# A change to a kernel

A Trainium2 kernel in raw Bass for eight cores. Each change is traced through the code before it is run; then its result is given, and at the end why.

## The inputs

From the reference program:

~~~python
kernel_name = 'mk_seq_preln_d1_jaxref_1024_d74f6b'
def setup_inputs(seed: int = 0):
    np.random.seed(seed)
    _w = jnp.asarray
    def _L0_attn_setup():
        import math
        import jax, jax.numpy as jnp
        import numpy as np
        HEADS = 16
        REL_WINDOW = 128
        key = jax.random.key(seed)
        k1, k2, k3, k4, k5 = jax.random.split(key, 5)
        b, s, d = (2, 2048, 1024)
        hd = d // HEADS
        R = 2 * REL_WINDOW + 1
        return {'x': jax.random.normal(k1, (b, s, d), dtype=jnp.float32), 'Wqkv': jax.random.normal(k2, (3 * d, d), dtype=jnp.float32) * (1.0 / math.sqrt(d)), 'bqkv': jax.random.normal(k3, (3 * d,), dtype=jnp.float32) * 0.02, 'Wr': jax.random.normal(k4, (R, hd), dtype=jnp.float32) * (1.0 / math.sqrt(hd)), 'br': jax.random.normal(k5, (R,), dtype=jnp.float32) * 0.02}
    _L0_attn_in = _L0_attn_setup()
    def _L0_ffn_setup():
        import jax, jax.numpy as jnp
        import numpy as np
        H_DIM, E_DIM = (1024, 512)
        N_SHARED, N_ROUTED, TOP_K = (2, 16, 4)
        B, S = (4, 2048)
        key = jax.random.key(seed)
        ks = jax.random.split(key, 6)
        sc = 1.0 / np.sqrt(H_DIM)
        ec = 1.0 / np.sqrt(E_DIM)
        return {'x': jax.random.normal(ks[0], (B, S, H_DIM), dtype=jnp.float32), 'shared_up': jax.random.uniform(ks[1], (N_SHARED, E_DIM, H_DIM), jnp.float32, -sc, sc), 'shared_down': jax.random.uniform(ks[2], (N_SHARED, H_DIM, E_DIM), jnp.float32, -ec, ec), 'routed_up': jax.random.uniform(ks[3], (N_ROUTED, E_DIM, H_DIM), jnp.float32, -sc, sc), 'routed_down': jax.random.uniform(ks[4], (N_ROUTED, H_DIM, E_DIM), jnp.float32, -ec, ec), 'router_w': jax.random.uniform(ks[5], (N_ROUTED, H_DIM), jnp.float32, -sc, sc)}
    _L0_ffn_in = _L0_ffn_setup()
    _d = {
        "L0_attn_x": _L0_attn_in["x"],
        "L0_attn_Wqkv": _L0_attn_in["Wqkv"],
        "L0_attn_bqkv": _L0_attn_in["bqkv"],
        "L0_attn_Wr": _L0_attn_in["Wr"],
        "L0_attn_br": _L0_attn_in["br"],
        "L0_ffn_shared_up": _L0_ffn_in["shared_up"],
        "L0_ffn_shared_down": _L0_ffn_in["shared_down"],
        "L0_ffn_routed_up": _L0_ffn_in["routed_up"],
        "L0_ffn_routed_down": _L0_ffn_in["routed_down"],
        "L0_ffn_router_w": _L0_ffn_in["router_w"],
    }
    _x0 = _d["L0_attn_x"]
    _d["L0_attn_x"] = jax.random.normal(jax.random.fold_in(jax.random.key(seed), 1), (4, 4096, 1024), dtype=_x0.dtype)
    del _x0
    return _d
~~~

## The kernel

This version passes the check below. Parts that the changes do not touch are left out, as marked.

~~~python
import contextlib
import numpy as np
import ml_dtypes
import concourse.bass as bass
import concourse.mybir as mybir
from concourse.bass_utils import run_bass_kernel_spmd
F32 = mybir.dt.float32
BF16 = mybir.dt.bfloat16
AF = mybir.ActivationFunctionType
ALU = mybir.AluOpType
AX = mybir.AxisListType
BF = ml_dtypes.bfloat16
H, HD, D, S, NQ = 16, 64, 1024, 4096, 2048
NKC, NQT, NE, ED = 32, 16, 18, 512
NG = 32
EPS = 1e-5
MSLACK = 24.0
VR, VL, VO, VB = 0, 1, 2, 3
# ... lines 19 to 24 stand in the diff
        qt = qblk * 4 + j
        if band_piece(kc, qt) is not None:
            v = VB
        elif kc >= 16:
            v = VO
        else:
            v = VR if kc > qt else VL
# ... lines 32 to 36 left out
def build_program():
    nc = bass.Bass("TRN2", target_bir_lowering=False)
    es = contextlib.ExitStack()
    din = lambda n, s, dt=F32: nc.dram_tensor(n, s, dt, kind="ExternalInput")
    xT = din("xT", [D, S])
    wqT = din("wqT", [D, D]); wkT = din("wkT", [D, D]); wvT = din("wvT", [D, D])
    bq_i = din("bq", [128, 8]); bk_i = din("bk", [128, 8])
    bv_row = din("bv_row", [1, D])
    wrpadT = din("wrpadT", [64, 512]); brpad_i = din("brpad", [1, 512])
    wedge_i = din("wedge", [128, 8, 64]); bedge_i = din("bedge", [64, 1])
    hsel_i = din("hsel", [128, 8, 64], BF16)
    wupT = din("wupT", [NE, D, ED]); wdnT = din("wdnT", [NE, ED, D])
    wrtT = din("wrtT", [D, 16])
# ... lines 50 to 52 left out
    out_d = nc.dram_tensor("out", [D, NQ], F32, kind="ExternalOutput")
    k_hbm = nc.dram_tensor("k_hbm", [8, 128, S], BF16)
    q_hbm = nc.dram_tensor("q_hbm", [8, 128, NQ], BF16)
    v_hbm = nc.dram_tensor("v_hbm", [NKC, 128, D], BF16)
    e_hbm = nc.dram_tensor("e_hbm", [2, 64, NQ], BF16)
    rp_hbm = nc.dram_tensor("rp_hbm", [2, 8, 128, 512], BF16)
    gate_hbm = nc.dram_tensor("gate_hbm", [16, 1024], BF16)
    sbt = lambda n, s, dt: es.enter_context(nc.sbuf_tensor(n, s, dt))
    x_own = sbt("x_own", [128, 16384], F32)
    big1 = sbt("big1", [128, 24576], BF16)
    f32s = sbt("f32s", [128, 8192], F32)
    big3 = sbt("big3", [128, 8192], BF16)
    f32c = sbt("f32c", [128, 4096], F32)
    bfc = sbt("bfc", [128, 4096], BF16)
# ... lines 67 to 72 stand in the diff
    wedge = sbt("wedge_sb", [128, 512], BF16)
    hsel = sbt("hsel_sb", [128, 512], BF16)
    bedge = sbt("bedge_sb", [128, 1], F32)
    bq_sb = sbt("bq_sb", [128, 8], F32)
    bk8_sb = sbt("bk8_sb", [128, 8], F32)
    bVbc = sbt("bVbc", [128, 1024], BF16)
    wraug = sbt("wraug", [128, 512], BF16)
# ... lines 80 to 98 stand in the diff
             for hh in range(2)] for b in range(2)]
    vaug = [F32S_B[:, b * 6144:(b + 1) * 6144] for b in range(2)]
    rpsb = F32S_B[:, 12288:16384]
    pos = [big3[:, b * 3072:(b + 1) * 3072] for b in range(2)]
    pch = [bfc[:, i * 1024:(i + 1) * 1024] for i in range(4)]
# ... lines 104 to 107 left out
    xln2 = big1[:, 0:8192]
    act = big1[:, 8192:12288]
    wup = [big1[:, 12288:16384], big1[:, 16384:20480]]
    wdn = [big1[:, 20480:24576], big3[:, 0:4096]]
    wrt_sb = big3[:, 4096:4224]
    acc = f32s
    grow = bfc[0:1, 0:1024]
    gateT = bfc[0:16, 1024:2048]
    sqP3 = bfc[:, 2048:2560]
    SP = [es.enter_context(nc.psum_tensor("SP0", [128, 1024], F32)),
          es.enter_context(nc.psum_tensor("SP1", [128, 1024], F32))]
    OA = es.enter_context(nc.psum_tensor("OA", [128, 512], F32))
    OB = es.enter_context(nc.psum_tensor("OB", [128, 512], F32))
    PP = [es.enter_context(nc.psum_tensor("PP0", [128, 512], F32)),
          es.enter_context(nc.psum_tensor("PP1", [128, 512], F32))]
    OO = [OA, OB]
    VP = SP[0]
    NRM = SP[1][0:64, 0:512]
# ... lines 126 to 142 stand in the diff
    d_wrt, d_gst, d_row, d_out = sems("d_wrt d_gst d_row d_out")
    d_we = sems("d_we0 d_we1")
    s_c2, t_su, v_su, s_sq2, t_sq2, v_ex, v_v2, s_r2, v_r2, t_b2, v_b2, v_x2 = sems(
        "s_c2 t_su v_su s_sq2 t_sq2 v_ex v_v2 s_r2 v_r2 t_b2 v_b2 v_x2")
# ... lines 147 to 170 stand in the diff
        E.dma_start(out=bass.AP(rp_hbm, b * 8 * 128 * 512,
                                [[512, 128], [128 * 512, 8], [1, 512]]),
                    in_=rpsb.rearrange("p (n r) -> p n r", n=8)).then_inc(d_rpw, 16)
        E.wait_ge(d_rpw, 16 * (g + 1))
        E.dma_start(out=pos[b].rearrange("p (n k) -> p n k", n=8),
                    in_=bass.AP(rp_hbm, b * 8 * 128 * 512 + 128,
# ... lines 177 to 182 stand in the diff
                       (bq_sb[:, :], bq_i.ap()), (bk8_sb[:, :], bk_i.ap()),
                       (f32c[0:1, 2048:3072], bv_row.ap()),
# ... lines 185 to 193 stand in the diff
                hbm = k_hbm if j < 8 else q_hbm
# ... lines 195 to 217 stand in the diff
            if th:
                E.wait_ge(d_row, 256)
# ... lines 220 to 227 left out
            for c in range(8):
                E.wait_ge(v_o, th * 8 + c + 1)
                E.dma_start(out=out_d.ap()[c * 128:(c + 1) * 128,
# ... lines 231 to 288 stand in the diff
            E.dma_start(out=wrt_sb[:, c * 16:(c + 1) * 16],
                        in_=wrtT.ap()[c * 128:(c + 1) * 128, :]).then_inc(d_wrt, 16)
# ... lines 291 to 304 left out
    def mm(E, dst, lhsT, rhs, start, stop):
        return E.matmul(dst, lhsT, rhs, start=start, stop=stop, skip_group_check=True)
    def tensor_norms(E, s_i, j):
        g = pr_base[s_i] + j
        fc = j % 8
        E.wait_ge(v_sqp, g + 1)
        if j == 0 and s_i:
            if s_i <= 4:
                E.wait_ge(s_nq, s_i)
            else:
                E.wait_ge(v_nk, s_i)
        if j == 8:
# ... lines 317 to 326 stand in the diff
            E.wait_ge(v_rp, n - 1)
        j = r % 4
        mm(E, PP[n % 2][:, :],
# ... lines 330 to 336 stand in the diff
            k_t = kaug[(g // 4) % 2][hh][0:66, kc * 128:(kc + 1) * 128]
            bank = SP[c % 2][:, hh * 512:(hh + 1) * 512]
            for lo, hi, v in spans:
                r = mm(E, bank[:, lo * 128:hi * 128], k_t,
                       qaug[b][hh][0:66, v * 512 + lo * 128:v * 512 + hi * 128],
                       True, v != VB)
                if v == VB:
                    for j in range(lo, hi):
                        col = (hh * 4 + j) * 384 + band_piece(kc, qblk * 4 + j) * 128
                        r = mm(E, bank[:, j * 128:(j + 1) * 128], pos[b][:, col:col + 128],
# ... lines 347 to 359 stand in the diff
        for jp in range(2):
            mm(E, VP[:, jp * 512:(jp + 1) * 512], ones_bf[0:1, :],
               rowbf[0:1, jp * 512:(jp + 1) * 512], True, True)
        mm(E, PP[0][0:64, :], ones_bf[0:1, 0:64], rowbf[0:1, 1024:1536], True, True)
# ... lines 364 to 429 stand in the diff
            if qblk == 3 and kc == 16:
                E.wait_ge(v_patch, 2 * ch + 2)
# ... lines 432 to 442 stand in the diff
            tensor_pv(E, c)
        for th in range(2):
            E.wait_ge(s_c2, th + 1)
            for h2 in range(2):
# ... lines 447 to 449 left out
                for c in range(8):
                    r = mm(E, OA[0:1, :], ones_bf[:, 0:1],
# ... lines 452 to 456 left out
                for c in range(8):
                    E.wait_ge(s_sq2, k * 8 + c + 1)
                    mm(E, OB[0:1, :], ones_bf[:, 0:1], sqP3[:, :],
                       c == 0, c == 7).then_inc(t_sq2, 1)
            E.wait_ge(v_r2, th + 1)
            for h2 in range(2):
                if h2:
                    E.wait_ge(v_b2, th * 2 + h2)
                mm(E, OA[:, :], ones_bf[0:1, :],
# ... lines 466 to 484 left out
            for e in range(NE):
# ... lines 486 to 498 left out
                for u in range(8):
                    ec, jp = u // 2, u % 2
# ... lines 501 to 504 left out
                    for dc in range(8):
                        r = mm(E, PP[u % 2][:, :],
                               wup[we][:, dc * 512 + ec * 128:dc * 512 + (ec + 1) * 128],
                               xln2[:, dc * 1024 + jp * 512:dc * 1024 + (jp + 1) * 512],
                               dc == 0, dc == 7)
# ... lines 510 to 513 left out
                for d in range(16):
                    hc, jp = d // 2, d % 2
                    if d >= 2:
                        E.wait_ge(v_d, n * 16 + d - 1)
                    for ec in range(4):
                        r = mm(E, PP[d % 2][:, :],
                               wdn[we][:, ec * 1024 + hc * 128:ec * 1024 + (hc + 1) * 128],
                               act[:, ec * 1024 + jp * 512:ec * 1024 + (jp + 1) * 512],
                               ec == 0, ec == 3)
                    r.then_inc(t_d, 1)
    def vector_rp(E, g):
        for r in range(8):
            n = g * 8 + r
            E.wait_ge(t_rp, n + 1)
            if r == 0 and g:
                E.wait_ge(d_rpw, 16 * g)
            E.tensor_copy(rpsb[:, r * 512:(r + 1) * 512], PP[n % 2][:, :]).then_inc(v_rp, 1)
        if g % 4 in (0, 3):
            j, p, ecol, col = (0, 0, 384, 0) if g % 4 == 0 else (3, 2, 128, 1)
            E.drain()
            for hh in range(2):
                E.tensor_copy(scal[:, 24 + hh:25 + hh],
                              rpsb[:, (hh * 4 + j) * 512 + ecol:(hh * 4 + j) * 512 + ecol + 1])
            E.drain()
            E.wait_ge(d_pos[g % 2], 16 * (g // 2 + 1))
            for hh in range(2):
                at = (hh * 4 + j) * 384 + p * 128
                E.tensor_scalar(ptmp, pos[g % 2][:, at:at + 128], scal[:, 24 + hh:25 + hh],
                                nbr[:, col:col + 1], ALU.subtract, ALU.mult)
                E.drain()
                E.tensor_scalar(pos[g % 2][:, at:at + 128], ptmp, scal[:, 24 + hh:25 + hh],
# ... lines 545 to 553 stand in the diff
        E.tensor_copy(rowbf[0:1, 1024:1536], f32c[0:1, 3072:3584])
# ... lines 555 to 561 stand in the diff
        E.tensor_copy(bVbc[:, :], VP[:, 0:1024])
        E.tensor_copy(f32c[0:64, 0:512], PP[0][0:64, :])
        E.reduce_max(scal[0:64, 0:1], PP[1][0:64, 128:385], axis=AX.X)
        E.drain().then_inc(v_mx, 1)
        E.tensor_scalar(f32c[0:64, 512:1024], f32c[0:64, 0:512], -1.0, None, ALU.mult)
        E.drain()
        E.tensor_max(f32c[0:64, 512:1024], f32c[0:64, 512:1024], f32c[0:64, 0:512])
        E.drain()
        E.reduce_max(scal[0:64, 3:4], f32c[0:64, 640:897], axis=AX.X)
# ... lines 571 to 644 stand in the diff
            E.wait_ge(t_pv, NKC * (g + 1))
            E.tensor_copy(osb[0], OA[:, :]).then_inc(v_oa, 1)
            E.tensor_copy(osb[1], OB[:, :]).then_inc(v_ob, 1)
            E.drain()
            E.reciprocal(rec[0:64, :], osb[0][64:128, :])
            E.reciprocal(rec[64:128, :], osb[1][0:64, :])
            E.drain()
            E.tensor_mul(onm[0:64, :], osb[0][0:64, :], rec[0:64, :])
# ... lines 653 to 659 stand in the diff
        W0, W1, W2, KEEP = rw[:, 0:16], rw[:, 16:32], rw[:, 32:48], rw[:, 48:64]
        MX, SM = rw[:, 64:65], rw[:, 65:66]
        for th in range(2):
            toff = th * 1024
            for h2 in range(2):
                k = th * 2 + h2
                E.wait_ge(t_su, k + 1)
                E.tensor_scalar(f32c[0:1, 2048 + h2 * 512:2560 + h2 * 512], OA[0:1, :],
                                1.0 / 1024, None, ALU.mult).then_inc(v_su, 1)
                E.wait_ge(t_sq2, (k + 1) * 8)
                E.tensor_scalar(f32c[0:1, 3072 + h2 * 512:3584 + h2 * 512], OB[0:1, :],
                                1.0 / 1024, None, ALU.mult).then_inc(v_ex, 1)
# ... lines 672 to 678 left out
            E.tensor_scalar(EX2, EX2, 1.0, EPS, ALU.mult, ALU.add)
            E.drain()
            E.reciprocal(f32c[0:1, 1024:2048], EX2)
# ... lines 682 to 697 left out
            for tc in range(8):
# ... lines 699 to 736 left out
                E.tensor_copy(gateT[:, tc * 128:(tc + 1) * 128],
                              OA[0:16, 0:128]).then_inc(v_gt, 1)
            for e in range(NE):
                n = th * NE + e
                if e >= 2:
                    r_i = th * 16 + e - 2
                    E.wait_ge(t_gb, r_i + 1)
                    for u in range(8):
                        ec, jp = u // 2, u % 2
                        E.wait_ge(s_u, n * 8 + u + 1)
                        E.tensor_mul(act[:, ec * 1024 + jp * 512:ec * 1024 + (jp + 1) * 512],
                                     f32c[:, jp * 512:(jp + 1) * 512],
                                     OO[jp][:, :]).then_inc(v_ac, 1)
                for d in range(16):
                    hc, jp = d // 2, d % 2
                    dst = acc[:, hc * 1024 + jp * 512:hc * 1024 + (jp + 1) * 512]
                    E.wait_ge(t_d, n * 16 + d + 1)
                    if e == 0:
                        E.tensor_copy(dst, PP[d % 2][:, :]).then_inc(v_d, 1)
                    else:
                        E.tensor_add(dst, dst, PP[d % 2][:, :]).then_inc(v_d, 1)
            E.drain()
            for c in range(8):
                if th * 8 + c:
                    E.wait_ge(d_out, 16 * (th * 8 + c))
# ... lines 762 to 794 stand in the diff
                    E.wait_ge(t_nrm, g - 3)
                if g == 0:
# ... lines 797 to 805 stand in the diff
            E.wait_ge(t_qk, c + 1)
            if c >= 4:
                E.wait_ge(t_pv, c - 3)
            E.activation(pch[c % 4], SP[c % 2][:, :], AF.Exp).then_inc(s_exp, 1)
        for th in range(2):
            toff = th * 1024
            if th == 0:
                E.wait_ge(v_epf, NG)
                E.wait_ge(t_pv, NG * NKC)
            else:
                E.wait_ge(t_d, 16 * NE)
            for c in range(8):
                E.copy(xln2[:, c * 1024:(c + 1) * 1024],
                       x_own[:, c * 2048 + toff:c * 2048 + toff + 1024])
            E.drain().then_inc(s_c2, 1)
            for h2 in range(2):
                k = th * 2 + h2
                for c in range(8):
                    if k * 8 + c:
                        E.wait_ge(t_sq2, k * 8 + c)
                    E.square(sqP3[:, :], xln2[:, c * 1024 + h2 * 512:c * 1024 + h2 * 512 + 512]
                             ).then_inc(s_sq2, 1)
            E.wait_ge(v_v2, th + 1)
            E.sqrt(f32c[0:1, 0:1024], f32c[0:1, 1024:2048]).then_inc(s_r2, 1)
# ... lines 830 to 833 left out
            for e in range(NE):
                n = th * NE + e
                for u in range(8):
                    ec, jp = u // 2, u % 2
# ... lines 838 to 856 left out
def _prep_core_inputs(inputs, c):
# ... lines 858 to 860 left out
    if key not in _CACHE:
        Wqkv = np.asarray(inputs["L0_attn_Wqkv"]).reshape(16, 3, 64, 1024)
        WQ = Wqkv[:, 0].reshape(1024, 1024)
        WK = Wqkv[:, 1].reshape(1024, 1024)
        WV = Wqkv[:, 2].reshape(1024, 1024)
# ... lines 866 to 874 left out
        hsel = np.zeros((128, 8, 64), np.float32)
        for fc in range(8):
# ... lines 877 to 890 left out
        _CACHE[key] = dict(
            wqT=np.ascontiguousarray(WQ.T), wkT=np.ascontiguousarray(WK.T),
            wvT=np.ascontiguousarray(WV.T),
# ... lines 894 to 897 left out
            hsel=hsel.astype(BF), WrT=WrT, br=br,
# ... lines 899 to 903 left out
    bedge = np.zeros((64, 1), np.float32)
# ... lines 905 to 913 left out
    d.update(xT=xTc, wedge=wedge, bedge=bedge, nbr=nbr)
# ... lines 915 to 929 left out
~~~

## The check

Each version is built for the chip and then run in the instruction-level simulator with its race detector on. The run must end, and the outputs must be finite and agree with the reference within bounds. A version can fail by a data race, a semaphore race, a deadlock, NaN or inf, wrong values, a read of memory that it has not written, or a refusal by the build. The simulator fills memory that was never written with NaN and refuses most reads of bytes that still belong to an earlier tile.

## Change 1, to the kernel above

~~~diff
--- before.py
+++ after.py
@@ -19,6 +19,10 @@
 def band_piece(kc, qt):
     p = (kc if kc != 31 else -1) - qt + 1
     return p if 0 <= p < 3 else None
+def kc_at(c):
+    return (4 * (c // NKC % 4) + 5 + c % NKC) % NKC
+def rp_step(g):
+    return 2 if g == 0 else (g - 1) * NKC + 12
 def q_spans(qblk, kc):
     out = []
     for j in range(4):
@@ -67,6 +71,7 @@
     edgt = sbt("edgt", [128, 2048], F32)
     rw = sbt("rw", [128, 80], F32)
     ones_bf = sbt("ones_bf", [128, 128], BF16)
+    mean_bf = sbt("mean_bf", [128, 128], BF16)
     iden_bf = sbt("iden_bf", [128, 128], BF16)
     iota_sb = sbt("iota_sb", [128, 16], F32)
     nbr = sbt("nbr_sb", [128, 2], F32)
@@ -80,19 +85,23 @@
     scal = sbt("scal", [128, 32], F32)
     scb = sbt("scb", [128, 32], BF16)
     rowbf = sbt("rowbf", [128, 2048], BF16)
+    X_B = bass.AP(x_own, 0, [[16384, 128], [1, 16384]]).bitcast(BF16)
+    B1_F = bass.AP(big1, 0, [[24576, 128], [1, 24576]]).bitcast(F32)
+    F32S_B = bass.AP(f32s, 0, [[8192, 128], [1, 8192]]).bitcast(BF16)
+    wq, wk, wv = [X_B[:, i * 8192:(i + 1) * 8192] for i in range(3)]
+    xslab = [x_own[:, 12288:16384], B1_F[:, 4096:8192]]
+    xlnsl = [big3[:, 0:4096], big3[:, 4096:8192], big1[:, 0:4096]]
     T1 = f32c[:, 0:1024]
     T2 = f32c[:, 1024:2048]
-    BC1 = f32c[:, 512:1024]
-    BC2 = f32c[:, 1024:1536]
+    BC1 = f32c[:, 1024:1536]
+    BC2 = f32c[:, 1536:2048]
     sqn = f32c[0:64, 2048:4096]
     edg = edgt[0:64, :]
-    xslab = [f32s[:, 0:4096], f32s[:, 4096:8192]]
-    xlnsl = [big3[:, 0:4096], big3[:, 4096:8192]]
     kst = [bfc[:, i * 512:(i + 1) * 512] for i in range(4)]
-    sqr = [bfc[:, 2048 + i * 512:2560 + i * 512] for i in range(2)]
-    vstage = bfc[:, 3072:4096]
-    ebf = big3[0:64, 0:4096]
-    F32S_B = bass.AP(f32s, 0, [[8192, 128], [1, 8192]]).bitcast(BF16)
+    sqr = [bfc[:, 2048 + i * 512:2560 + i * 512] for i in range(4)]
+    vstage = [F32S_B[:, 6144 + i * 1024:7168 + i * 1024] for i in range(2)]
+    xsq = [F32S_B[:, 8192 + i * 512:8704 + i * 512] for i in range(2)]
+    ebf = F32S_B[0:64, 8192:12288]
     kaug = [[big1[:, (b * 2 + hh) * 4096:(b * 2 + hh + 1) * 4096] for hh in range(2)]
             for b in range(2)]
     qaug = [[big1[:, 16384 + (b * 2 + hh) * 2048:16384 + (b * 2 + hh + 1) * 2048]
@@ -126,17 +135,21 @@
     EDP = SP[1][0:64, 512:1024]
     def sems(names):
         return [es.enter_context(nc.semaphore(n)) for n in names.split()]
-    d_const, d_w, d_br, d_xo, d_vst, d_e = sems("d_const d_w d_br d_xo d_vst d_e")
+    d_const, d_w, d_wk, d_wq, d_wv, d_br, d_xo, d_e = sems(
+        "d_const d_w d_wk d_wq d_wv d_br d_xo d_e")
     d_x = sems("d_x0 d_x1")
+    d_vst = sems("d_vst0 d_vst1")
     d_kst = sems("d_kst0 d_kst1 d_kst2 d_kst3")
-    v_rows0, t_bc0, v_bc0, v_wr2, v_mx, s_sq0, v_c2b, p_ones = sems(
-        "v_rows0 t_bc0 v_bc0 v_wr2 v_mx s_sq0 v_c2b p_ones")
-    s_cast, s_sq, t_sq, v_var, s_rs, v_row, t_bc, v_bcc, v_xln = sems(
-        "s_cast s_sq t_sq v_var s_rs v_row t_bc v_bcc v_xln")
+    v_rows0, t_bc0, v_bc0, v_wr2, v_mx, s_sq0, p_ones = sems(
+        "v_rows0 t_bc0 v_bc0 v_wr2 v_mx s_sq0 p_ones")
+    s_cast, s_sq, t_sq, v_st, v_var, s_rs, v_xln = sems(
+        "s_cast s_sq t_sq v_st v_var s_rs v_xln")
     t_pr, s_pr, t_v, v_v, v_sqp, t_nrm, v_nk, s_nq, v_ed, v_km, s_km, v_e = sems(
         "t_pr s_pr t_v v_v v_sqp t_nrm v_nk s_nq v_ed v_km s_km v_e")
-    d_kv = sems("d_kv0 d_kv1")
+    d_k = sems("d_k0 d_k1")
+    d_v = sems("d_v0 d_v1")
     d_q = sems("d_q0 d_q1")
+    d_er = sems("d_er0 d_er1")
     d_pos = sems("d_pos0 d_pos1")
     d_rpw, t_rp, v_rp, v_patch = sems("d_rpw t_rp v_rp v_patch")
     t_qk, s_exp, t_pv, v_oa, v_ob, v_epf = sems("t_qk s_exp t_pv v_oa v_ob v_epf")
@@ -147,24 +160,33 @@
     t_lg, v_lg, s_ex, v_g, t_g, v_gt = sems("t_lg v_lg s_ex v_g t_g v_gt")
     t_gb, t_u, s_u, v_ac, t_d, v_d, v_o = sems("t_gb t_u s_u v_ac t_d v_d v_o")
     pr_base = [16 * s if s < 4 else 64 + 8 * (s - 4) for s in range(9)]
-    MUr = f32c[0:1, 1536:2048]
-    VARr = f32c[0:1, 0:512]
-    MSQ = f32c[0:1, 512:1024]
-    INVr = f32c[0:1, 1024:1536]
     MUB = f32c[:, 2048:3072]
     IVB = f32c[:, 3072:4096]
     MU2 = f32c[0:1, 2048:3072]
     EX2 = f32c[0:1, 3072:4096]
-    def sync_q_loads(E, g):
+    def sync_x(E, s_i):
+        E.dma_start(out=xslab[s_i % 2].rearrange("p (c q) -> p c q", c=8),
+                    in_=bass.AP(xT, s_i * 512, [[S, 128], [128 * S, 8], [1, 512]])
+                    ).then_inc(d_x[s_i % 2], 16)
+    def sync_q_rows(E, g):
         b, ch, q0 = g % 2, g // 4, (g % 4) * 512
         for hh in range(2):
             E.dma_start(out=qaug[b][hh][0:64, :].rearrange("p (v q) -> p v q", v=4),
                         in_=bass.AP(q_hbm, (ch * 128 + hh * 64) * NQ + q0,
                                     [[NQ, 64], [0, 4], [1, 512]])).then_inc(d_q[b], 16)
+    def sync_e_store(E, blk):
+        E.wait_ge(v_e, blk + 1)
+        E.dma_start(out=bass.AP(e_hbm, blk * 512, [[NQ, 64], [64 * NQ, 2], [1, 512]]),
+                    in_=ebf.rearrange("p (n q) -> p n q", n=2)[:, :, blk * 512:(blk + 1) * 512]
+                    ).then_inc(d_e, 16)
+    def sync_e_rows(E, g):
+        b, ch, q0 = g % 2, g // 4, (g % 4) * 512
+        E.wait_ge(d_e, 16 * min(g + 1, 4))
+        for hh in range(2):
             E.dma_start(out=qaug[b][hh][64:66, :].rearrange("p (v q) -> p v q", v=4),
                         in_=bass.AP(e_hbm, (ch * 2 + hh) * NQ + q0,
                                     [[64 * NQ, 2], [16 * NQ, 4], [1, 512]])
-                        ).then_inc(d_q[b], 16)
+                        ).then_inc(d_er[b], 16)
     def sync_pos(E, g):
         b = g % 2
         E.wait_ge(v_rp, 8 * (g + 1))
@@ -177,6 +199,7 @@
                                 [[511, 128], [128 * 512, 8], [1, 384]])
                     ).then_inc(d_pos[b], 16)
     def sync_program(E):
+        sync_x(E, 0)
         for dst, s in ((iden_bf[:, :], iden_i.ap()), (iota_sb[:, :], iota_i.ap()),
                        (nbr[:, :], nbr_i.ap()),
                        (hsel[:, :].rearrange("p (f c) -> p f c", f=8), hsel_i.ap()),
@@ -185,9 +208,12 @@
                        (bedge[0:64, :], bedge_i.ap()),
                        (f32c[0:1, 3072:3584], brpad_i.ap())):
             E.dma_start(out=dst, in_=s).then_inc(d_const, 16)
+        sync_x(E, 1)
         E.wait_ge(v_rows0, 1)
         E.dma_start(out=wraug[66:67, :], in_=rowbf[0:1, 1024:1536]).then_inc(d_br, 16)
         E.dma_start(out=wraug[67:68, :], in_=rowbf[0:1, 1536:2048]).then_inc(d_br, 16)
+        E.wait_ge(v_xln, 1)
+        sync_x(E, 2)
         for s_i in range(8):
             for j in range(pr_base[s_i + 1] - pr_base[s_i]):
                 g = pr_base[s_i] + j
@@ -195,23 +221,39 @@
                 E.wait_ge(s_pr, g + 1)
                 E.dma_start(out=hbm.ap()[j % 8, :, s_i * 512:(s_i + 1) * 512],
                             in_=kst[g % 4]).then_inc(d_kst[g % 4], 16)
+            if s_i == 1:
+                E.wait_ge(d_kst[0], 16 * 3)
+                E.wait_ge(p_ones, 1)
+                sync_q_rows(E, 0)
             for tc in range(4):
                 kc = s_i * 4 + tc
-                E.wait_ge(v_v, kc + 1)
-                E.dma_start(out=v_hbm.ap()[kc], in_=vstage).then_inc(d_vst, 16)
-        E.wait_ge(v_e, 1)
-        E.dma_start(out=bass.AP(e_hbm, 0, [[NQ, 64], [64 * NQ, 2], [1, NQ]]),
-                    in_=ebf.rearrange("p (n q) -> p n q", n=2)).then_inc(d_e, 16)
-        E.wait_ge(d_e, 16)
+                if s_i == 7 and tc == 2:
+                    sync_e_store(E, 0)
+                E.wait_ge(v_v, 2 * kc + 2)
+                E.dma_start(out=v_hbm.ap()[kc], in_=vstage[kc % 2]).then_inc(d_vst[kc % 2], 16)
+                if tc == 2 and s_i + 3 < 8:
+                    E.wait_ge(v_xln, s_i + 2)
+                    sync_x(E, s_i + 3)
+                if s_i == 7 and tc == 2:
+                    sync_e_rows(E, 0)
+        E.wait_ge(d_kst[0], 16 * 7)
+        sync_q_rows(E, 1)
+        sync_e_store(E, 1)
+        E.wait_ge(t_v, 64)
+        for c in range(8):
+            E.dma_start(out=x_own[:, c * 2048:(c + 1) * 2048],
+                        in_=xT.ap()[c * 128:(c + 1) * 128, 0:2048]).then_inc(d_xo, 16)
+        sync_e_rows(E, 1)
+        sync_e_store(E, 2)
+        sync_e_store(E, 3)
+        sync_pos(E, 0)
+        sync_pos(E, 1)
         for i in range(4):
             E.wait_ge(d_kst[i], 16 * 24)
-        E.wait_ge(p_ones, 1)
-        sync_q_loads(E, 0)
-        sync_pos(E, 0)
-        for g in range(NG - 1):
-            if g:
-                E.wait_ge(t_qk, NKC * g)
-            sync_q_loads(E, g + 1)
+        for g in range(1, NG - 1):
+            E.wait_ge(t_qk, NKC * g)
+            sync_q_rows(E, g + 1)
+            sync_e_rows(E, g + 1)
             sync_pos(E, g + 1)
         for th in range(2):
             E.wait_ge(v_gt, 8 * (th + 1))
@@ -231,58 +273,53 @@
                                            th * 1024:(th + 1) * 1024],
                             in_=T2).then_inc(d_out, 16)
         E.wait_ge(d_out, 256)
-    def gpsimd_pair_loads(E, ch):
-        b = ch % 2
-        if ch >= 2:
-            E.wait_ge(t_pv, 4 * NKC * (ch - 1))
-        va = vaug[b].rearrange("p (k c) -> p k c", c=192)
+    def gpsimd_k_load(E, ch):
         for hh in range(2):
-            E.dma_start(out=kaug[b][hh][0:64, :],
-                        in_=k_hbm.ap()[ch, hh * 64:(hh + 1) * 64, :]).then_inc(d_kv[b], 16)
-            E.dma_start(out=va[:, :, hh * 128:hh * 128 + 64],
-                        in_=bass.AP(v_hbm, ch * 128 + hh * 64,
-                                    [[D, 128], [128 * D, NKC], [1, 64]])
-                        ).then_inc(d_kv[b], 16)
+            E.dma_start(out=kaug[ch % 2][hh][0:64, :],
+                        in_=k_hbm.ap()[ch, hh * 64:(hh + 1) * 64, :]).then_inc(d_k[ch % 2], 16)
+    def gpsimd_v_load(E, ch, lo, hi):
+        va = vaug[ch % 2].rearrange("p (k c) -> p k c", c=192)
+        for hh in range(2):
+            E.dma_start(out=va[:, lo:hi, hh * 128:hh * 128 + 64],
+                        in_=bass.AP(v_hbm, lo * 128 * D + ch * 128 + hh * 64,
+                                    [[D, 128], [128 * D, hi - lo], [1, 64]])
+                        ).then_inc(d_v[ch % 2], 16)
     def gpsimd_program(E):
         E.dma_start(out=wraug[0:64, :], in_=wrpadT.ap()).then_inc(d_w, 16)
         E.dma_start(out=wedge[:, :].rearrange("p (f c) -> p f c", f=8),
                     in_=wedge_i.ap()).then_inc(d_w, 16)
-        for c in range(8):
-            E.dma_start(out=big1[:, c * 1024:(c + 1) * 1024],
-                        in_=wqT.ap()[c * 128:(c + 1) * 128, :]).then_inc(d_w, 16)
-            E.dma_start(out=big1[:, 8192 + c * 1024:8192 + (c + 1) * 1024],
-                        in_=wkT.ap()[c * 128:(c + 1) * 128, :]).then_inc(d_w, 16)
-            E.dma_start(out=big1[:, 16384 + c * 1024:16384 + (c + 1) * 1024],
-                        in_=wvT.ap()[c * 128:(c + 1) * 128, :]).then_inc(d_w, 16)
-        for s_i in range(8):
-            b = s_i % 2
-            if s_i >= 2:
-                E.wait_ge(v_xln, s_i - 1)
+        for dst, src, sem in ((wk, wkT, d_wk), (wq, wqT, d_wq), (wv, wvT, d_wv)):
             for c in range(8):
-                E.dma_start(out=xslab[b][:, c * 512:(c + 1) * 512],
-                            in_=xT.ap()[c * 128:(c + 1) * 128, s_i * 512:(s_i + 1) * 512]
-                            ).then_inc(d_x[b], 16)
-            if s_i < 4:
-                for c in range(8):
-                    E.dma_start(out=x_own[:, c * 2048 + s_i * 512:c * 2048 + (s_i + 1) * 512],
-                                in_=xT.ap()[c * 128:(c + 1) * 128, s_i * 512:(s_i + 1) * 512]
-                                ).then_inc(d_xo, 16)
-        E.wait_ge(t_v, 32)
+                E.dma_start(out=dst[:, c * 1024:(c + 1) * 1024],
+                            in_=src.ap()[c * 128:(c + 1) * 128, :]).then_inc(sem, 16)
+        E.memset(big1[64:68, 16384:24576], 1.0)
+        E.drain()
+        E.memset(vaug[0].rearrange("p (k c) -> p k c", c=192)[:, :, 64:128], 1.0)
+        E.drain().then_inc(p_ones, 1)
+        E.wait_ge(t_v, 48)
+        E.memset(big1[64:66, 0:8192], 1.0)
+        E.drain().then_inc(p_ones, 1)
         E.wait_ge(v_xln, 8)
-        for b in range(2):
-            E.memset(big1[64:66, b * 8192:(b + 1) * 8192], 1.0)
-            E.drain()
-            if b == 0:
-                E.memset(big1[64:68, 16384:24576], 1.0)
-                E.drain()
-            E.memset(vaug[b].rearrange("p (k c) -> p k c", c=192)[:, :, 64:128], 1.0)
-            E.drain().then_inc(p_ones, 1)
-        E.wait_ge(p_ones, 2)
+        E.memset(big1[64:66, 8192:16384], 1.0)
+        E.drain().then_inc(p_ones, 1)
+        E.wait_ge(d_vst[0], 16 * 14)
+        E.wait_ge(d_vst[1], 16 * 14)
+        gpsimd_v_load(E, 0, 0, 28)
+        E.wait_ge(d_kst[0], 16 * 23)
+        gpsimd_k_load(E, 0)
+        E.wait_ge(d_vst[0], 16 * 16)
+        E.wait_ge(d_vst[1], 16 * 16)
+        gpsimd_v_load(E, 0, 28, 32)
         for i in range(4):
             E.wait_ge(d_kst[i], 16 * 24)
-        E.wait_ge(d_vst, 16 * 32)
-        for ch in range(8):
-            gpsimd_pair_loads(E, ch)
+        E.wait_ge(d_e, 64)
+        E.memset(vaug[1].rearrange("p (k c) -> p k c", c=192)[:, :, 64:128], 1.0)
+        E.drain().then_inc(p_ones, 1)
+        for ch in range(1, 8):
+            if ch >= 2:
+                E.wait_ge(t_pv, 4 * NKC * (ch - 1))
+            gpsimd_k_load(E, ch)
+            gpsimd_v_load(E, ch, 0, 32)
         E.wait_ge(t_pv, NG * NKC)
         E.wait_ge(v_epf, NG)
         for c in range(8):
@@ -317,10 +354,18 @@
             E.wait_ge(v_nk, s_i + 1)
             if s_i:
                 E.wait_ge(v_ed, s_i)
-        r = mm(E, NRM, hsel[:, fc * 64:(fc + 1) * 64], sqr[g % 2], fc == 0, fc == 7)
+        r = mm(E, NRM, hsel[:, fc * 64:(fc + 1) * 64], sqr[g % 4], fc == 0, fc == 7)
         if j >= 8:
             r = mm(E, EDP, wedge[:, fc * 64:(fc + 1) * 64], kst[g % 4], fc == 0, fc == 7)
         r.then_inc(t_nrm, 1)
+    def tensor_stats(E, s_i, c):
+        n = s_i * 8 + c
+        if c == 0 and s_i:
+            E.wait_ge(v_st, s_i)
+        E.wait_ge(s_cast, n + 1)
+        mm(E, OA[:, :], mean_bf[:, :], xlnsl[s_i % 3][:, c * 512:(c + 1) * 512], c == 0, c == 7)
+        E.wait_ge(s_sq, n + 1)
+        mm(E, OB[:, :], mean_bf[:, :], xsq[c % 2], c == 0, c == 7).then_inc(t_sq, 1)
     def tensor_rp(E, g, r):
         n = g * 8 + r
         if n >= 2:
@@ -330,7 +375,7 @@
            qaug[g % 2][r // 4][0:68, VB * 512 + j * 128:VB * 512 + (j + 1) * 128],
            wraug[0:68, :], True, True).then_inc(t_rp, 1)
     def tensor_qk(E, c):
-        g, kc = c // NKC, c % NKC
+        g, kc = c // NKC, kc_at(c)
         b, qblk = g % 2, g % 4
         spans = q_spans(qblk, kc)
         for hh in range(2):
@@ -347,13 +392,13 @@
                                iden_bf[:, :], False, j == hi - 1)
         r.then_inc(t_qk, 1)
     def tensor_pv(E, c):
-        g, kc = c // NKC, c % NKC
+        g, i, kc = c // NKC, c % NKC, kc_at(c)
         va = vaug[(g // 4) % 2]
         for hh in range(2):
-            if kc == 0 and g:
+            if i == 0 and g:
                 E.wait_ge(v_oa if hh == 0 else v_ob, g)
             r = mm(E, OO[hh][:, :], va[:, kc * 192 + hh * 64:kc * 192 + hh * 64 + 128],
-                   pch[c % 4][:, hh * 512:(hh + 1) * 512], kc == 0, kc == NKC - 1)
+                   pch[c % 4][:, hh * 512:(hh + 1) * 512], i == 0, i == NKC - 1)
         r.then_inc(t_pv, 1)
     def tensor_program(E):
         E.wait_ge(v_rows0, 1)
@@ -364,66 +409,65 @@
         E.wait_ge(v_wr2, 1)
         mm(E, PP[1][0:64, :], ones_bf[0:64, 0:64], sqr[0][0:64, :],
            True, True).then_inc(t_bc0, 1)
-        E.wait_ge(d_w, 26 * 16)
         E.wait_ge(v_bc0, 1)
+        for c in range(8):
+            tensor_stats(E, 0, c)
         for s_i in range(8):
-            b = s_i % 2
-            E.wait_ge(s_cast, s_i + 1)
-            if s_i:
-                E.wait_ge(v_bcc, s_i)
-            for c in range(8):
-                mm(E, OA[0:1, :], ones_bf[:, 0:1], xlnsl[b][:, c * 512:(c + 1) * 512],
-                   c == 0, c == 7)
-            for c in range(8):
-                E.wait_ge(s_sq, s_i * 8 + c + 1)
-                mm(E, OB[0:1, :], ones_bf[:, 0:1], pch[3][:, (c % 2) * 512:(c % 2) * 512 + 512],
-                   c == 0, c == 7).then_inc(t_sq, 1)
-            E.wait_ge(v_row, s_i + 1)
-            mm(E, OA[:, :], ones_bf[0:1, :], rowbf[0:1, 0:512], True, True)
-            mm(E, OB[:, :], ones_bf[0:1, :], rowbf[0:1, 512:1024], True, True).then_inc(t_bc, 1)
+            x_s = xlnsl[s_i % 3]
             E.wait_ge(v_xln, s_i + 1)
+            if s_i == 0:
+                E.wait_ge(d_wk, 128)
             n_g = pr_base[s_i + 1] - pr_base[s_i]
-            for j in range(n_g + 2):
-                if j < n_g:
-                    g = pr_base[s_i] + j
-                    fc = j % 8
-                    woff = 8192 if j < 8 else 0
+            for u in range(n_g + 8):
+                if u < n_g:
+                    g = pr_base[s_i] + u
+                    fc = u % 8
+                    w_t = wk if u < 8 else wq
+                    if s_i == 0 and u == 8:
+                        E.wait_ge(d_wq, 128)
                     if g >= 2:
                         E.wait_ge(s_pr, g - 1)
                     for dc in range(8):
                         r = mm(E, PP[g % 2][:, :],
-                               big1[:, woff + dc * 1024 + fc * 128:
-                                    woff + dc * 1024 + (fc + 1) * 128],
-                               xlnsl[b][:, dc * 512:(dc + 1) * 512], dc == 0, dc == 7)
+                               w_t[:, dc * 1024 + fc * 128:dc * 1024 + (fc + 1) * 128],
+                               x_s[:, dc * 512:(dc + 1) * 512], dc == 0, dc == 7)
                     r.then_inc(t_pr, 1)
-                if j >= 2:
-                    tensor_norms(E, s_i, j - 2)
-            for tc in range(4):
-                kc = s_i * 4 + tc
-                if kc:
-                    E.wait_ge(v_v, kc)
-                for jp in range(2):
+                else:
+                    h = u - n_g
+                    tc, jp = h // 2, h % 2
+                    n = s_i * 8 + h
+                    if s_i == 0 and h == 0:
+                        E.wait_ge(d_wv, 128)
+                    if n >= 2:
+                        E.wait_ge(v_v, n - 1)
                     for dc in range(8):
                         r = mm(E, VP[:, jp * 512:(jp + 1) * 512],
-                               xlnsl[b][:, dc * 512 + tc * 128:dc * 512 + (tc + 1) * 128],
-                               big1[:, 16384 + dc * 1024 + jp * 512:
-                                    16384 + dc * 1024 + (jp + 1) * 512],
+                               x_s[:, dc * 512 + tc * 128:dc * 512 + (tc + 1) * 128],
+                               wv[:, dc * 1024 + jp * 512:dc * 1024 + (jp + 1) * 512],
                                dc == 0, dc == 7)
-                r.then_inc(t_v, 1)
-        E.wait_ge(v_v, 32)
+                    r.then_inc(t_v, 1)
+                    if h and s_i + 2 < 8:
+                        tensor_stats(E, s_i + 2, h - 1)
+                if 3 <= u < n_g + 3:
+                    tensor_norms(E, s_i, u - 3)
+                if s_i == 0 and 1 <= u < 9:
+                    tensor_stats(E, 1, u - 1)
+            if s_i + 2 < 8:
+                tensor_stats(E, s_i + 2, 7)
+        E.wait_ge(v_v, 64)
         E.wait_ge(s_pr, 96)
         E.wait_ge(v_nk, 8)
         E.wait_ge(d_br, 32)
-        E.wait_ge(d_q[0], 64)
-        for r in range(8):
-            tensor_rp(E, 0, r)
         for c in range(NG * NKC):
-            g, kc = c // NKC, c % NKC
+            g, i, kc = c // NKC, c % NKC, kc_at(c)
             qblk, ch = g % 4, g // 4
-            if kc == 0:
-                E.wait_ge(d_q[g % 2], 64 * (g // 2 + 1))
+            if i == 0:
+                E.wait_ge(d_q[g % 2], 32 * (g // 2 + 1))
+                E.wait_ge(d_er[g % 2], 32 * (g // 2 + 1))
                 if qblk == 0:
-                    E.wait_ge(d_kv[ch % 2], 64 * (ch // 2 + 1))
+                    E.wait_ge(p_ones, 2 if ch == 0 else 4)
+                    E.wait_ge(d_k[ch % 2], 32 * (ch // 2 + 1))
+            if i == 26:
                 E.wait_ge(d_pos[g % 2], 16 * (g // 2 + 1))
             if qblk == 0 and kc == 31:
                 E.wait_ge(v_patch, 2 * ch + 1)
@@ -432,11 +476,16 @@
             if c >= 2:
                 E.wait_ge(s_exp, c - 1)
             tensor_qk(E, c)
-            if g + 1 < NG and 10 <= kc < 18:
-                if kc == 10:
-                    E.wait_ge(d_q[(g + 1) % 2], 64 * ((g + 1) // 2 + 1))
-                tensor_rp(E, g + 1, kc - 10)
+            for gr in (0, g + 1):
+                if gr < NG and 0 <= c - rp_step(gr) < 8:
+                    if c == rp_step(gr):
+                        E.wait_ge(d_q[gr % 2], 32 * (gr // 2 + 1))
+                        E.wait_ge(d_er[gr % 2], 32 * (gr // 2 + 1))
+                    tensor_rp(E, gr, c - rp_step(gr))
             if c >= 2:
+                if (c - 2) % (4 * NKC) == 0:
+                    p = (c - 2) // (4 * NKC)
+                    E.wait_ge(d_v[p % 2], 32 * (p // 2 + 1) + (32 if p % 2 == 0 else 0))
                 tensor_pv(E, c - 2)
         for c in (NG * NKC - 2, NG * NKC - 1):
             E.wait_ge(s_exp, c + 1)
@@ -545,9 +594,54 @@
                                 None, ALU.add)
                 E.drain()
             E.drain().then_inc(v_patch, 1)
+    def vector_ln(E, s_i, k):
+        b = s_i % 2
+        if k == 0:
+            E.wait_ge(t_sq, (s_i + 1) * 8)
+            E.tensor_copy(BC1, OA[:, :])
+            E.drain()
+            E.tensor_mul(BC2, BC1, BC1)
+            E.drain()
+        elif k == 1:
+            E.tensor_sub(BC2, OB[:, :], BC2)
+            E.drain().then_inc(v_st, 1)
+            E.tensor_scalar(BC2, BC2, 1.0, EPS, ALU.mult, ALU.add)
+            E.drain()
+        elif k == 2:
+            E.reciprocal(BC2[:, 0:256], BC2[:, 0:256])
+        elif k == 3:
+            E.reciprocal(BC2[:, 256:512], BC2[:, 256:512])
+            E.drain().then_inc(v_var, 1)
+        else:
+            c = (k - 4) // 2 * 2
+            t3 = T1.rearrange("p (c q) -> p c q", c=2)
+            if k % 2 == 0:
+                E.tensor_sub(t3, xslab[b][:, c * 512:(c + 2) * 512].rearrange(
+                    "p (c q) -> p c q", c=2), BC1.unsqueeze(1).to_broadcast([128, 2, 512]))
+                E.drain()
+            else:
+                if k == 5:
+                    E.wait_ge(s_rs, s_i + 1)
+                E.tensor_mul(xlnsl[s_i % 3][:, c * 512:(c + 2) * 512].rearrange(
+                    "p (c q) -> p c q", c=2), t3, BC2.unsqueeze(1).to_broadcast([128, 2, 512]))
+                E.drain()
+                if k == 11:
+                    E.drain().then_inc(v_xln, 1)
+    def vector_bias_rows(E, blk):
+        lo, hi = blk * 512, (blk + 1) * 512
+        ET = f32c[0:64, lo:hi]
+        E.tensor_scalar(ET, sqn[:, lo:hi], scal[0:64, 18:19], scal[0:64, 5:6], ALU.mult, ALU.add)
+        E.drain()
+        E.tensor_sub(ET, edg[:, lo:hi], ET)
+        E.drain()
+        E.tensor_copy(ebf[:, lo:hi], ET)
+        E.drain()
+        E.tensor_sub(ebf[:, 2048 + lo:2048 + hi], ET, ebf[:, lo:hi])
+        E.drain().then_inc(v_e, 1)
     def vector_program(E):
         E.wait_ge(d_const, 9 * 16)
         E.memset(ones_bf[:, :], 1.0)
+        E.memset(mean_bf[:, :], 1.0 / 1024)
         E.memset(wraug[64:68, :], 0.0)
         E.tensor_scalar(bk8_sb[:, :], bk8_sb[:, :], 0.125, None, ALU.mult)
         E.tensor_copy(rowbf[0:1, 0:1024], f32c[0:1, 2048:3072])
@@ -555,7 +649,7 @@
         E.drain()
         E.tensor_sub(rowbf[0:1, 1536:2048], f32c[0:1, 3072:3584], rowbf[0:1, 1024:1536])
         E.drain().then_inc(v_rows0, 1)
-        E.wait_ge(d_w, 26 * 16)
+        E.wait_ge(d_w, 32)
         E.tensor_mul(sqr[0][0:64, :], wraug[0:64, :], wraug[0:64, :])
         E.drain().then_inc(v_wr2, 1)
         E.wait_ge(t_bc0, 1)
@@ -571,74 +665,50 @@
         E.drain()
         E.tensor_scalar(scal[0:64, 5:6], scal[0:64, 3:4], -MSLACK, None, ALU.add)
         E.drain().then_inc(v_bc0, 1)
+        for k in range(12):
+            vector_ln(E, 0, k)
         for s_i in range(8):
-            b = s_i % 2
-            E.wait_ge(t_sq, (s_i + 1) * 8)
-            E.tensor_scalar(MUr, OA[0:1, :], 1.0 / 1024, None, ALU.mult)
-            E.tensor_scalar(VARr, OB[0:1, :], 1.0 / 1024, None, ALU.mult)
-            E.drain()
-            E.tensor_mul(MSQ, MUr, MUr)
-            E.drain()
-            E.tensor_sub(VARr, VARr, MSQ)
-            E.drain()
-            E.tensor_scalar(VARr, VARr, 1.0, EPS, ALU.mult, ALU.add)
-            E.drain()
-            E.reciprocal(MSQ, VARr)
-            E.drain().then_inc(v_var, 1)
-            E.wait_ge(s_rs, s_i + 1)
-            E.tensor_copy(rowbf[0:1, 0:512], MUr)
-            E.tensor_copy(rowbf[0:1, 512:1024], INVr)
-            E.drain().then_inc(v_row, 1)
-            E.wait_ge(t_bc, s_i + 1)
-            E.tensor_copy(BC1, OA[:, :])
-            E.tensor_copy(BC2, OB[:, :])
-            E.drain().then_inc(v_bcc, 1)
-            for c in range(8):
-                E.tensor_sub(T1[:, 0:512], xslab[b][:, c * 512:(c + 1) * 512], BC1)
-                E.drain()
-                E.tensor_mul(xlnsl[b][:, c * 512:(c + 1) * 512], T1[:, 0:512], BC2)
-                E.drain()
-            E.drain().then_inc(v_xln, 1)
             n_g = pr_base[s_i + 1] - pr_base[s_i]
-            for j in range(n_g):
-                g = pr_base[s_i] + j
-                E.wait_ge(s_pr, g + 1)
-                if g >= 2:
-                    E.wait_ge(t_nrm, g - 1)
-                E.tensor_mul(sqr[g % 2], kst[g % 4], kst[g % 4]).then_inc(v_sqp, 1)
-                if j == min(9, n_g - 1):
+            for u in range(n_g + 8):
+                if u == 11:
                     E.wait_ge(t_nrm, pr_base[s_i] + 8)
                     E.reduce_max(scal[0:64, 8 + s_i:9 + s_i], NRM, axis=AX.X
                                  ).then_inc(v_nk, 1)
-            if n_g == 16:
-                E.wait_ge(t_nrm, pr_base[s_i] + 16)
-                E.tensor_scalar(edg[:, s_i * 512:(s_i + 1) * 512], EDP, bedge[0:64, 0:1],
-                                None, ALU.add).then_inc(v_ed, 1)
-            for tc in range(4):
-                kc = s_i * 4 + tc
-                E.wait_ge(t_v, kc + 1)
-                if kc:
-                    E.wait_ge(d_vst, 16 * kc)
-                E.tensor_add(vstage, VP[:, 0:1024], bVbc[:, :])
-                E.drain().then_inc(v_v, 1)
-        E.drain()
-        E.reduce_max(scal[0:64, 16:17], scal[0:64, 8:16], axis=AX.X)
-        E.drain().then_inc(v_km, 1)
-        E.wait_ge(s_km, 1)
-        E.tensor_add(scal[0:64, 18:19], scal[0:64, 17:18], scal[0:64, 2:3])
-        E.drain()
-        E.wait_ge(s_nq, 4)
-        E.wait_ge(t_v, 32)
-        ET = f32c[0:64, 0:2048]
-        E.tensor_scalar(ET, sqn, scal[0:64, 18:19], scal[0:64, 5:6], ALU.mult, ALU.add)
-        E.drain()
-        E.tensor_sub(ET, edg, ET)
-        E.drain()
-        E.tensor_copy(ebf[:, 0:2048], ET)
-        E.drain()
-        E.tensor_sub(ebf[:, 2048:4096], ET, ebf[:, 0:2048])
-        E.drain().then_inc(v_e, 1)
+                    if s_i == 7:
+                        E.drain()
+                        E.reduce_max(scal[0:64, 16:17], scal[0:64, 8:16], axis=AX.X)
+                        E.drain().then_inc(v_km, 1)
+                        E.wait_ge(s_km, 1)
+                        E.tensor_add(scal[0:64, 18:19], scal[0:64, 17:18], scal[0:64, 2:3])
+                        E.drain()
+                        E.wait_ge(s_nq, 4)
+                        vector_bias_rows(E, 0)
+                if u == 19 and n_g == 16:
+                    E.wait_ge(t_nrm, pr_base[s_i] + 16)
+                    E.tensor_scalar(edg[:, s_i * 512:(s_i + 1) * 512], EDP, bedge[0:64, 0:1],
+                                    None, ALU.add).then_inc(v_ed, 1)
+                if u < n_g:
+                    g = pr_base[s_i] + u
+                    E.wait_ge(s_pr, g + 1)
+                    if g >= 4:
+                        E.wait_ge(t_nrm, g - 3)
+                    E.tensor_mul(sqr[g % 4], kst[g % 4], kst[g % 4]).then_inc(v_sqp, 1)
+                else:
+                    h = u - n_g
+                    kc, jp = s_i * 4 + h // 2, h % 2
+                    E.wait_ge(t_v, s_i * 8 + h + 1)
+                    if kc >= 2:
+                        E.wait_ge(d_vst[kc % 2], 16 * (kc // 2))
+                    E.tensor_add(vstage[kc % 2][:, jp * 512:(jp + 1) * 512],
+                                 VP[:, jp * 512:(jp + 1) * 512],
+                                 bVbc[:, jp * 512:(jp + 1) * 512]).then_inc(v_v, 1)
+                k = u - 9 if s_i == 0 else u
+                if s_i + 1 < 8 and 0 <= k < 12:
+                    vector_ln(E, s_i + 1, k)
+        vector_bias_rows(E, 1)
         vector_rp(E, 0)
+        vector_bias_rows(E, 2)
+        vector_bias_rows(E, 3)
         for g in range(NG):
             if g + 1 < NG:
                 vector_rp(E, g + 1)
@@ -653,7 +723,7 @@
             E.tensor_mul(onm[64:128, :], osb[1][64:128, :], rec[64:128, :])
             E.drain()
             if g == 0:
-                E.wait_ge(d_xo, 32 * 16)
+                E.wait_ge(d_xo, 8 * 16)
             dst = x_own[:, (g // 4) * 2048 + (g % 4) * 512:(g // 4) * 2048 + (g % 4) * 512 + 512]
             E.tensor_add(dst, dst, onm)
             E.drain().then_inc(v_epf, 1)
@@ -762,33 +832,39 @@
                 E.tensor_add(T2, acc[:, c * 1024:(c + 1) * 1024],
                              x_own[:, c * 2048 + toff:c * 2048 + toff + 1024])
                 E.drain().then_inc(v_o, 1)
+    def scalar_stats(E, s_i, c):
+        n = s_i * 8 + c
+        if c == 0:
+            E.wait_ge(d_x[s_i % 2], 16 * (s_i // 2 + 1))
+            if s_i >= 3:
+                E.wait_ge(t_v, 8 * (s_i - 2))
+        x_c = xslab[s_i % 2][:, c * 512:(c + 1) * 512]
+        E.copy(xlnsl[s_i % 3][:, c * 512:(c + 1) * 512], x_c).then_inc(s_cast, 1)
+        if n >= 2:
+            E.wait_ge(t_sq, n - 1)
+        E.square(xsq[c % 2], x_c).then_inc(s_sq, 1)
+    def scalar_rstd(E, s_i):
+        E.wait_ge(v_var, s_i + 1)
+        E.sqrt(BC2, BC2).then_inc(s_rs, 1)
     def scalar_program(E):
         E.wait_ge(v_mx, 1)
         E.sqrt(scal[0:64, 2:3], scal[0:64, 0:1]).then_inc(s_sq0, 1)
         E.wait_ge(d_const, 9 * 16)
+        for c in range(8):
+            scalar_stats(E, 0, c)
+        scalar_rstd(E, 0)
         for s_i in range(8):
-            b = s_i % 2
-            E.wait_ge(d_x[b], 128 * (s_i // 2 + 1))
-            if s_i >= 2:
-                E.wait_ge(t_v, 4 * (s_i - 1))
-            for c in range(8):
-                E.copy(xlnsl[b][:, c * 512:(c + 1) * 512], xslab[b][:, c * 512:(c + 1) * 512])
-            E.drain().then_inc(s_cast, 1)
-            for c in range(8):
-                n = s_i * 8 + c
-                if c < 2 and s_i:
-                    E.wait_ge(d_vst, 16 * 4 * s_i)
-                if n >= 2:
-                    E.wait_ge(t_sq, n - 1)
-                E.square(pch[3][:, (c % 2) * 512:(c % 2) * 512 + 512],
-                         xlnsl[b][:, c * 512:(c + 1) * 512]).then_inc(s_sq, 1)
-            E.wait_ge(v_var, s_i + 1)
-            E.sqrt(INVr, MSQ).then_inc(s_rs, 1)
             n_g = pr_base[s_i + 1] - pr_base[s_i]
             for j in range(n_g):
                 g = pr_base[s_i] + j
                 fc = j % 8
                 bias = bk8_sb if j < 8 else bq_sb
+                if s_i == 0 and j < 8:
+                    scalar_stats(E, 1, j)
+                if s_i == 0 and j == 14:
+                    scalar_rstd(E, 1)
+                if 0 < s_i < 7 and j == 5:
+                    scalar_rstd(E, s_i + 1)
                 E.wait_ge(t_pr, g + 1)
                 if g >= 4:
                     E.wait_ge(d_kst[g % 4], 16 * (g // 4))
@@ -797,9 +873,12 @@
                     E.wait_ge(v_rows0, 1)
                 E.activation(kst[g % 4], PP[g % 2][:, :], AF.Identity, bias=bias[:, fc:fc + 1],
                              scale=0.125 if j < 8 else 1.0).then_inc(s_pr, 1)
-            if n_g == 16:
-                E.wait_ge(t_nrm, pr_base[s_i] + 16)
-                E.sqrt(sqn[:, s_i * 512:(s_i + 1) * 512], NRM).then_inc(s_nq, 1)
+            for c in range(8):
+                if s_i + 2 < 8:
+                    scalar_stats(E, s_i + 2, c)
+                if n_g == 16 and c == 4:
+                    E.wait_ge(t_nrm, pr_base[s_i] + 16)
+                    E.sqrt(sqn[:, s_i * 512:(s_i + 1) * 512], NRM).then_inc(s_nq, 1)
         E.wait_ge(v_km, 1)
         E.sqrt(scal[0:64, 17:18], scal[0:64, 16:17]).then_inc(s_km, 1)
         for c in range(NG * NKC):
~~~

### Trace

1. Hunks in diff order:
 - `kc_at` and `rp_step` are new: a rotated key order, and rp steps moved into the main loop.
 - `mean_bf` is added (256 B per partition).
 - Weights alias `x_own[:, 0:12288]`. `xslab` becomes `x_own` 12288:16384 and big1 (bf16) 8192:16384. A third `xlnsl` sits in big1 0:4096.
 - `vstage`, `xsq` and `ebf` alias f32s. `sqr` has four slots.
 - Semaphores are split: `d_wk/d_wq/d_wv`, `d_vst`, `d_k`, `d_v`, `d_er`, `v_st`.
 - Sync: `sync_x`, `sync_q_rows`, four `sync_e_store` blocks, `sync_e_rows`, and a new order with `sync_pos`.
 - Gpsimd: weight loads, ones memsets, split K/V loads.
 - Tensor: `tensor_stats`, V halves, rotated QK/PV.
 - Vector: `vector_ln`, `vector_bias_rows`, a new order around `vector_rp(E, 0)`.
 - Scalar: `scalar_stats`, `scalar_rstd`.

2. Aliases. Is big1 free when `kaug` and `qaug` are written?
 - `qaug` (16384:24576) has no other user.
 - `kaug[0]` overlaps xlnsl[2], used by slabs 2 and 5. The memset waits `t_v` 48, the end of slab 5's V.
 - `kaug[1]` overlaps xslab[1], last read for slab 7. Its memset waits `v_xln` 8.
 - The `vaug[1]` region (6144:12288) overlaps `vstage`, `xsq` and `ebf`. Gpsimd waits `d_vst` 256 on both and `d_e` 64 first. Closed.

3. x_own reload. It overwrites the weights and xslab[0] after `t_v` 64, the last V matmul. The last `xslab[0]` read, slab 6's LN, comes before that. The add waits `d_xo` 128 for 8 DMAs. Consistent.

4. Slab pipeline.
 - `pr_base` is 0,16,32,48,64,72,80,88,96.
 - `scalar_stats(s)` overwrites xlnsl[s%3] after `t_v` 8*(s-2). For s=3 that is 8, slab 0's V.
 - `tensor_stats(s)` at c=0 waits `v_st` s, given once slab s-1's OA and OB are read.
 - Slab 0: vector reaches k=0 at u=9 and waits `t_sq` 16. Tensor gives it at u=8, which needs only vector's u=5. Scalar's `scalar_rstd(1)` at j=14 needs `v_var` 2 from vector u=12. No cycle.
 - Slabs 1 to 6: rstd at j=5 needs vector u=3.
 - Slab 7: vector u=11 waits `t_nrm` 96, given at tensor u=10, then `s_km`. Scalar has no work left in the slab and reaches `v_km`. Closed.
 - VP halves: V n waits `v_v` n-1, so bank n%2 has been read.

5. Store counts.
 - `sync_q_rows(0)` needs g=8 on kst[0], the third store: 48, matching.
 - `sync_q_rows(1)` needs g=24, the seventh: 112, matching.
 - `gpsimd_k_load(0)` needs g=88, the 23rd: matching.
 - V rows 0..27 need 14 stores on each semaphore: matching.
 - `d_v[0]` for pair 0 is four DMAs, 64: `32 * 1 + 32`. Pair 2 gives 96, matching.

6. Rotation. For qblk 0 the order is 5..31,0..4, and band keys 31,0..4 fall at i=26..31. For qblk 3 it starts at 17, and keys 11..16 fall at i=26..31. The `d_pos` wait at i=26 precedes every use, and the `v_patch` waits still apply.

7. kst against pch. `pch[0]` covers kst[0] and kst[1]. Does the first Exp wait for the stores of g=92 and g=93?
 - The old path ran through `d_kst[i]` 384 before the K/V loads.
 - Now QK 0 waits `d_q`, `d_er`, `p_ones` 2 and `d_k[0]`. Of the `d_kst` waits, the last stands behind only `d_kst[0]` 368.
 - `s_pr` 96 implies stores up to g=91 only.
 - The stores are issued on Sync well before slab 7's V stores, but the Trainium skill's DMA page says that completion is not FIFO per issuing engine. No printed wait covers those last stores. This is a possible race, with a long time gap in practice.

8. End of the prologue on Sync, in order: `sync_q_rows(E, 1)`, `sync_e_store(E, 1)`, `E.wait_ge(t_v, 64)`, x_own loads, `sync_e_rows(E, 1)`, `sync_e_store(E, 2)`, `sync_e_store(E, 3)`, `sync_pos(E, 0)`. Vector runs `vector_bias_rows(E, 1)`, `vector_rp(E, 0)`, `vector_bias_rows(E, 2)`, `vector_bias_rows(E, 3)`. Can both advance?
 - `v_e`: blk 0 in slab 7 gives 1, and blk 1 gives 2. `sync_e_store(1)` waits 2 and passes. `sync_e_rows(1)` waits `d_e` 32 and passes.
 - `sync_e_store(2)` runs `E.wait_ge(v_e, blk + 1)`, that is `v_e` 3. Only `vector_bias_rows(E, 2)` gives it, after `vector_rp(E, 0)`.

9. `vector_rp(E, 0)` in detail.
 - It waits `t_rp` 1..8, given by tensor at c=2..9, and copies to rpsb. Those steps need Exp, `d_v[0]` 64, `d_q[0]`, `d_er[0]` and Vector's own earlier `v_rp` copies, none of which depends on `v_e` 3. So `v_rp` reaches 8.
 - `if g % 4 in (0, 3)` holds for g=0. The branch runs `E.wait_ge(d_pos[g % 2], 16 * (g // 2 + 1))`, i.e. `d_pos[0]` 16.
 - The only increment of `d_pos[0]` at that point is `sync_pos(E, 0)`, placed after both e stores on Sync.
 - Sync waits for `v_e` 3 from Vector, and Vector waits for `d_pos[0]` 16 from Sync. Each is in program order on its own engine, so no timing breaks the cycle.
 - No other engine gives either: `v_e` is given only in `vector_bias_rows`, and gpsimd issues no pos load.

10. Is the cycle new? The old Vector wrote the whole of `ebf` and gave `v_e` before `vector_rp(E, 0)`, and Sync's only e store stood before `sync_pos(E, 0)`. The split into four blocks created it. Tensor then stops at c=26, at the `d_pos[0]` wait, and gpsimd at `d_e` 64.

11. Weighing. The unordered kst store against the first Exp is possible but separated by the whole V phase of slab 7. The Sync/Vector cycle is certain on every schedule. The forecast is a deadlock just after the eight rp copies of group 0, with Sync held at `v_e` 3 and Vector at `d_pos[0]` 16.

Verdict before the run: it deadlocks (chance of passing: 3 in 100).

### Result

The version deadlocked.

~~~text
DeadlockException: Deadlock detected!
simulate(): machine quiescent with 5 timeline(s) still parked — deadlock:
  Core 0: DVE waits for SP, SP waits for DVE.
  Core 0: DVE is stuck at I-17104 (EventSemaphore, just before kernel.py:590): d_pos0 (Sem150) is 0 and must be >= 16. SP I-361 (DMACopy, kernel.py:197) would add 16, but comes 7 instructions after I-354, where SP is stuck; 15 more instructions would add to it.
  Core 0: SP is stuck at I-354 (EventSemaphore, just before kernel.py:179): v_e (Sem141) is 2 and must be >= 3. DVE I-17121 (Drain, just before kernel.py:633) would add 1, but comes 17 instructions after I-17104, where DVE is stuck; 1 more instruction would add to it.
  Core 0: PE is stuck at I-3394 (EventSemaphore, just before kernel.py:343): v_rp (Sem154) is 8 and must be >= 9. DVE I-17132 (TensorCopy, kernel.py:579) would add 1, but comes 28 instructions after I-17104, where DVE is stuck; 247 more instructions would add to it.
  Core 0: PL is stuck at I-826 (EventSemaphore, just before kernel.py:316): d_e (Sem107) is 32 and must be >= 64. SP I-355 (DMACopy, kernel.py:179) would add 16, but comes 1 instruction after I-354, where SP is stuck; 1 more instruction would add to it.
  Core 0: ACT is stuck at I-22118 (EventSemaphore, just before kernel.py:888): t_qk (Sem156) is 15 and must be >= 16. PE I-3400 (Matmult, kernel.py:343) would add 1, but comes 6 instructions after I-3394, where PE is stuck; 1008 more instructions would add to it.
~~~

## Trying a fix

Steps 8 and 9 found this cycle: Sync at `v_e` 2 of 3, Vector at `d_pos0` 0 of 16. Giving blocks 2 and 3 before `vector_rp(E, 0)` breaks it. Separately, the group-2 wait for `d_e` 48 has blocks 2 and 3 in flight; it must take all 64.

~~~diff
--- before.py
+++ after.py
@@ -182,5 +182,5 @@
     def sync_e_rows(E, g):
         b, ch, q0 = g % 2, g // 4, (g % 4) * 512
-        E.wait_ge(d_e, 16 * min(g + 1, 4))
+        E.wait_ge(d_e, 16 * (g + 1 if g < 2 else 4))
         for hh in range(2):
             E.dma_start(out=qaug[b][hh][64:66, :].rearrange("p (v q) -> p v q", v=4),
@@ -707,7 +707,7 @@
                     vector_ln(E, s_i + 1, k)
         vector_bias_rows(E, 1)
-        vector_rp(E, 0)
         vector_bias_rows(E, 2)
         vector_bias_rows(E, 3)
+        vector_rp(E, 0)
         for g in range(NG):
             if g + 1 < NG:
~~~

`v_e` now reaches 4 without any wait on Sync, so both stores issue and `sync_pos(E, 0)` gives `d_pos0` 16. Tensor merely waits for `v_rp` meanwhile. The 64 wait follows all four stores on Sync and adds no cycle. The bias rows also keep their old place before the patch writes `ptmp`. Step 7's overlap stays a risk, but the completed 64-partition e store 0 follows those reads in its rings. Later aliases and counts have not yet run. Chance of passing: 83 in 100.

The patched version passed the check.

The run confirms that the deadlock is gone; it tested neither hunk alone, and the patched version was not run on a chip. The order swap cures the cycle. "must take all 64" overstates: `sync_pos` already waits for `d_rpw` behind both stores, which share its 16 engines. "without any wait on Sync" holds only from `v_e` 2 on; Vector's earlier V steps wait for `d_vst`. The line that places `ptmp` is left out, so the printed code does not show which bytes the patch writes.

## Why change 1 failed

Each engine runs its own stream in order, so no producer of a count may stand behind a wait that its consumer serves only later. The kernel before the change kept this rule: all of `ebf` was finished before `vector_rp(E, 0)`, and the one e store preceded `sync_pos(E, 0)`.

A chip would hang too (not run): the Trainium skill's page on debugging hangs lists an unsatisfiable set of semaphore waits as a cause.

The trace in hindsight. Steps 8 and 9 decided it.

Step 10 is false in "Tensor then stops at c=26, at the `d_pos[0]` wait". `rp_step(1)` is 12, so at c = 14 `tensor_rp` has n = 10 and waits for `v_rp` 9 while it is 8; `t_qk` is then 15, as reported. Its `d_e` wait for gpsimd is confirmed.

Step 7 is false in "No printed wait covers those last stores". `v_v` 64 implies `d_vst[0]` 240, which includes the store of kc = 28, issued after them. Within one ring a later packet's write comes after an earlier packet's read, and these 128-partition stores should use all 16 engines, so the reads of `kst` are over. The patched version keeps these lines and passed. Step 11 repeats the point when it calls the kst store unordered.

Step 2's "has no other user" is too broad: `wup[1]` and `wdn[0]` also lie in big1 16384:24576, though only for the later FFN phase, so its conclusion for the prologue stands.

To carry over. When one producer step is split into blocks whose stores are interleaved with another handshake, list the waits and increments of both engines in program order and check that no block's producer stands behind a wait that its consumer engine serves only later.
